# A change to a kernel

A Trainium2 kernel in raw Bass. Each change is traced through the code before it is run; then its result is given, and at the end why.

## The inputs

From the reference program:

~~~python
kernel_name = 'mk_early_fusion_embed_d1_tok_img1024_r4_af8871'
~~~

The reference program's inputs, by name, type and shape:

~~~text
x: float32 [32, 96, 96, 3]
x_txt: int32 [32, 32]
L0_tok_W_proj: float32 [256, 768]
L0_tok_b_proj: float32 [256]
L0_tok_pos_emb: float32 [36, 256]
L0_txt_weights: float32 [1026, 256]
L0_attn_W_x: float32 [512, 256]
L0_attn_b_x: float32 [512]
L0_attn_W_g: float32 [512, 256]
L0_attn_b_g: float32 [512]
L0_attn_conv_w: float32 [512, 1, 3]
L0_attn_conv_b: float32 [512]
L0_attn_A_raw: float32 [512, 16]
L0_attn_B_ssm: float32 [512, 16]
L0_attn_C_ssm: float32 [512, 16]
L0_attn_W_dt: float32 [512, 256]
L0_attn_b_dt: float32 [512]
L0_attn_W_out: float32 [256, 512]
L0_attn_b_out: float32 [256]
L0_attn_ln_g: float32 [256]
L0_attn_ln_b: float32 [256]
L0_ffn_router_w: float32 [4, 256]
L0_ffn_rn_g: float32 [256]
L0_ffn_rn_b: float32 [256]
L0_ffn_w1: float32 [4, 256, 512]
L0_ffn_ln_g: float32 [4, 512]
L0_ffn_ln_b: float32 [4, 512]
L0_ffn_w2: float32 [4, 512, 256]
L0_ffn_on_g: float32 [256]
L0_ffn_on_b: float32 [256]
~~~

## The kernel

This version passes the check below. Parts that the changes do not touch are left out, as marked.

~~~python
from contextlib import ExitStack
import concourse.bass as bass
from concourse import mybir
F32 = mybir.dt.float32
F32R = mybir.dt.float32r
I32 = mybir.dt.int32
U32 = mybir.dt.uint32
ALU = mybir.AluOpType
ACT = mybir.ActivationFunctionType
AX = mybir.AxisListType.X
P = 128
def build_kernel(nc, ins, out):
    B, IMG, _, CH = ins["x"].shape
    LT = ins["x_txt"].shape[1]
    D, PD = ins["L0_tok_W_proj"].shape
    PS = 16
    HP = IMG // PS
    LI = HP * HP
    L = LI + LT
    H, S = ins["L0_attn_A_raw"].shape
    E, _, HF = ins["L0_ffn_w1"].shape
    N = L * B
    NT = N // P
    TPT = P // B
    PARTS = [range(0, 8), range(8, NT)]
    NTI = LI // TPT
    DC, HC = D // P, H // P
    EPS = 1e-5
    BLOCKS = [(n, min(512, N - n)) for n in range(0, N, 512)]
    NB = len(BLOCKS)
    GB = B // 2
    ROWS = GB * HP
    CK = PD // P
    KT = CK // 2
    PWC = PS * CH
    NH0 = NT - NTI
    QN, QH = 16, H // HC // 16
    QC = QH * HC
    NBLK = [(2 * P * len(t) + E * (P - 1)) // P for t in PARTS]
    FIRST = [0, NBLK[0]]
    STRIDE = [len(t) + 1 for t in PARTS]
    NONE = [E * n for n in STRIDE]
    NK = sum(NBLK)
    TAB = (max(NBLK) + 3) // 4 * 4
    DEEP = 8
    FILL = 11
    FILLS = sum((n + FILL) // FILL for n in NONE)
    DX = D + 2
    LR = (L + 15) // 16 * 16
    stack = ExitStack()
    with stack:
        def sb(name, shape, dt=F32):
            return stack.enter_context(nc.sbuf_tensor(name, shape, dt))
        sems = {}
        def sem(name):
            if name not in sems:
                sems[name] = stack.enter_context(nc.semaphore(name))
            return sems[name]
        ident = sb("ident", [P, P])
# ... lines 60 to 64 left out
        rowid = sb("rowid", [P, 1])
# ... lines 66 to 117 left out
        rsum = sb("rsum", [P, NT])
        mA = sb("mA", [2, 1])
        mB = sb("mB", [2, 1])
        slot = sb("slot", [P, NT, 2], U32)
        base = (nc.sbuf_base + 63) // 64 * 64
        def at(name, shape, offset, dt=F32):
            return nc.alloc_sbuf_tensor_at(name, shape, dt, offset=offset)
        def size(*shape):
            n = 4
            for s in shape:
                n *= s
            return (n + 63) // 64 * 64
        def place(start, end, *wanted):
            got = []
            for name, shape, *dt in wanted:
                got.append(at(name, shape, start, *dt))
                start += size(*shape[1:])
            assert start <= end, (wanted[-1][0], start, end)
            return got
        R1 = base
        R2 = R1 + 2 * size(DC, N)
        R3 = R2 + 6 * size(DC, H)
        R4 = R3 + size(5 * N + 4 * B)
        R5 = R4 + size(P, L) + 2 * size(P, B)
        R6 = R5 + 3 * size(L * QC)
        R7 = R6 + size(2, D) + size(D) + 64
        TOP = nc.sbuf_usable_end
        xT_hi, xT_lo = place(R1, R2, ("xT_hi", [P, DC, N], F32R), ("xT_lo", [P, DC, N], F32R))
        h1, x2s = place(R1, R3, ("h1", [P, NT, D]), ("x2s", [P, NT, DX]))
        y, U2 = place(R4, R5, ("y", [P, P, L]), ("U2", [L, 2, P, B]))
        (gb1,) = place(R4 + 3 * size(B, L), R4 + 4 * size(B, L), ("gb1", [P, N]))
        WT = place(R2, R3, *[(f"WT{w}_{v}", [P, DC, H], F32R) for w in ("dt", "x", "g") for v in ("hi", "lo")])
        WT = [WT[0:2], WT[2:4], WT[4:6]]
        AUX = R1 + size(NT, D) + size(NT, DX)
        assert AUX >= R2
        Wo, zjunk, rwt, w1_lo, w1_hi, w2, ong_b, onb_b, ysb, before, beats, ties, ranks, lastk, etab, rowr, toid, tally, sl0, sl1, sl = place(
            AUX, R4, ("Wo", [P, HC, D]), ("zjunk", [P, 2, D]), ("rwt", [E, D]), ("w1_lo", [P, E, DC, HF], F32R),
            ("w1_hi", [P, E, DC, HF], F32R), ("w2", [P, E, HC, D]), ("ong_b", [P, D]), ("onb_b", [P, D]), ("ysb", [P, 2, D]), ("before", [P, E, E]), ("beats", [P, 5, E, E]),
            ("ties", [P, 5, E, E]), ("ranks", [P, 5, E]), ("lastk", [P, 4, E]), ("etab", [1, 48], I32),
            ("rowr", [1, 48], I32), ("toid", [P, 8], U32), ("tally", [P, NT + 2, E]),
            ("sl0", [P, 5, E]), ("sl1", [P, 2, 5]), ("sl", [P, 2, 5, E]))
        RAW = AUX + size(HC, D) + size(2, D) + size(D)
        assert AUX + size(HC, D) + size(2, D) + size(D) <= R2 + 2 * size(DC, H) and RAW + size(E, DC, HF) <= R3
        w1raw = at("w1raw", [P, E, DC, HF], RAW)
        XI, pT_lo1, pT_hi, WpT_hi, WpT_lo, Wpr, Wr0, Wr1, Wr2 = place(
            R3, R5, ("XI", [ROWS, 2, HP, PD]), ("pT_lo1", [P, KT, LI, B], F32R), ("pT_hi", [P, CK, LI, B], F32R),
            ("WpT_hi", [P, CK, D], F32R), ("WpT_lo", [P, CK, D], F32R), ("Wpr", [P, DC, PD]), ("Wr0", [P, HC, D]),
            ("Wr1", [P, HC, D]), ("Wr2", [P, HC, D]))
        Wr = [Wr0, Wr1, Wr2]
        pT_lo = [at("pT_lo0", [P, 2 * DC, N], R1, F32R), pT_lo1]
        ur, hb, gb0 = place(R3, R4, ("ur", [P, 2, N + 2 * B]), ("hb", [P, 2, N]), ("gb0", [P, N]))
        gb = [gb0, gb1]
        posD, tabl, tabl_hi, tabl_lo = place(
            R2 + 4 * size(DC, H), R3, ("posD", [B, LT, B], F32R), ("tabl", [LT + 2, D]), ("tabl_hi", [LT + 2, D], F32R),
            ("tabl_lo", [LT + 2, D], F32R))
        spt, spj = place(R4, R5, ("spt", [P, 4, 512]), ("spj", [P, 2, 512]))
        yT, r1, h0r, xb, xg, bT_hi, bT_lo, hn = place(
            R4 + size(P, L), R5, ("yT", [P, 2, HC, P]),
            ("r1", [P, 4, D]), ("h0r", [P, 4, D]), ("xb", [P, 3, D]), ("xg", [P, 4, DX]), ("bT_hi", [P, 2, DC, P], F32R),
            ("bT_lo", [P, 2, DC, P], F32R), ("hn", [P, 2, HF]))
        got, acc = place(R4, R4 + size(P, L), ("got", [P, DEEP, 2, D]), ("acc", [P, DEEP, D]))
        OH, posb, posb_hi, posb_lo, sel, h0s, xs, tok, tf, zrow = place(
            R5, R6, ("OH", [LT + 2, LT * B], F32R), ("posb", [LI, D]), ("posb_hi", [LI, D], F32R), ("posb_lo", [LI, D], F32R),
            ("sel", [LI, LI, B], F32R), ("h0s", [P, NH0, D]), ("xs", [P, 2, D]), ("tok", [B, LT], I32), ("tf", [B, 8, LT]),
            ("zrow", [QN, (L - 1) * QC // 4]))
        bpb = at("bpb", [LI, D], R5 + size(LT * B) + 2 * size(D))
        (Eb,) = place(R5, R6, ("Eb", [P, HC, L, S]))
        Tb = (place(R5, R6, *[(f"Tb{i}", [LR, L, QC]) for i in range(3)])
              + place(R4 + 2 * size(B, L), R4 + 3 * size(B, L), ("Tb3", [LR, L, QC]))
              + place(R1, R2, *[(f"Tb{i}", [LR, L, QC]) for i in range(4, 8)]))
        TOEP = [0, 1, 2, 3, 0, 1, 2, 3, 0, 1, 2, 4, 5, 6, 7, 0]
        toep_use = lambda q: TOEP[:q].count(TOEP[q]) + 1
        (hr,) = place(R5, R6, ("hr", [P, 3, HC, P]))
        (bo_hl,) = place(AUX + size(HC, D) + size(2, D), R3, ("bo_hl", [2, D], F32R))
        (xT2,) = place(R6, R7, ("xT2", [P, DC, P]))
        (zpad,) = place(R6 + size(H), R7, ("zpad", [P, DX]))
        ones2, ebk = place(R6 + size(H), R7, ("ones2", [2, P], F32R), ("ebk", [P, NK]))
        (busy,) = place(R6, R7, ("busy", [P, 512], F32R))
        (Kk,) = place(R6, TOP, ("Kk", [P, HC, L]))
        (kt,) = place(R6, TOP, ("kt", [LR, QN, QC]))
        Wor = place(R6, TOP, ("Wor0", [P, H]), ("Wor1", [P, H]))
        vec_rows, araw, bcs, amat, atmp, adt, wmix, winv, kio = place(
            R7, TOP, ("vec_rows", [52, P]), ("araw", [P, HC, S]), ("bcs", [P, 2, HC, S]), ("amat", [P, HC, S]),
            ("atmp", [P, HC, S]), ("adt", [P, HC, S]), ("wmix", [P, HC, S]), ("winv", [P, HC, S]), ("kio", [P, L]))
        gsel, past, picked, part_gb, kth, rowf = place(
            R7, TOP, ("gsel", [P, NK, 2, HC]), ("past", [P, E - 1, TAB]), ("picked", [P, E - 1, TAB]),
            ("part_gb", [P, TAB, 2, HC]), ("kth", [P, TAB]), ("rowf", [1, 2, TAB]))
        bo = zjunk[0:2, 1, :]
        h0d = nc.dram_tensor("h0_spill", [NT, P, D], F32).ap()
        xsd = [nc.dram_tensor(f"sorted_x{p}", [(NONE[p] + 1) * P, DX], F32).ap() for p in range(2)]
        yd = nc.dram_tensor("expert_y", [2 * N + NK * P, D], F32).ap()
        kpd = nc.dram_tensor("ssm_kernels", [QN, LR + L - 1, QC], F32).ap()
        bank = [stack.enter_context(nc.psum_tensor(f"bank{i}", [P, 512], F32)) for i in range(8)]
        x = ins["x"]
        img = x.rearrange("(g b) (hp py) w c -> g (b hp) py (w c)", g=2, py=PS)
        w_dram = [ins[n].rearrange("(c p) d -> p c d", p=P) for n in ("L0_attn_W_dt", "L0_attn_W_x", "L0_attn_W_g")]
        def rows(name):
            a = ins[name]
            while len(a.shape) > 1:
                a = a.rearrange("a b -> (a b)")
            return a.rearrange("(r p) -> r p", p=P)
        def vecs(name):
            first = 0
            for n in VECS:
                count = rows(n).shape[0]
                if n == name:
                    return first, count
                first += count
        VECS = ["L0_attn_b_x", "L0_attn_b_g", "L0_attn_b_dt", "L0_attn_conv_b", "L0_ffn_rn_g", "L0_ffn_rn_b",
                "L0_ffn_ln_g", "L0_ffn_ln_b"]
        NV = sum(rows(n).shape[0] for n in VECS)
        bx0, bg0, bdt0, cb0, rng0, rnb0, lng0, lnb0 = (vecs(n)[0] for n in VECS)
        state = lambda n: ins[n].rearrange("(c p) s -> p c s", p=P)
        TILE_ORDER = list(range(NTI, NT)) + list(range(NTI))
        BLOCK_ORDER = [3, 4, 0, 1, 2]
        H0_OUT = [(0, NH0), (NH0, NH0 + 3), (NH0 + 3, NH0 + 6), (NH0 + 6, NT)]
        def ready_tiles(nb):
            t0, t1 = BLOCKS[nb][0] // P, (BLOCKS[nb][0] + BLOCKS[nb][1]) // P
            return 1 + max(TILE_ORDER.index(t) for t in range(t0, t1))
        PREP = [("pos", 0), ("pos", 1), ("vec",)] + [("wp", c) for c in range(0, CK, 2)]
        IMAGES = [("img", half, g, wp) for g in range(2) for wp in range(HP) for half in range(2)]
        WEIGHTS = [("w", w, dc) for w in range(3) for dc in range(DC)]
        A_RING = PREP + IMAGES + WEIGHTS
        LAST_IMAGES = (len(PREP) + len(IMAGES) - 2, len(PREP) + len(IMAGES) - 1)
        A_STEPS = [("ring", q) for q in range(len(PREP))]
        ahead = list(range(len(PREP), len(A_RING)))
        for k in range(NT + 3):
            A_STEPS += [(f"a{s + 1}", TILE_ORDER[k - s]) for s in (3, 2, 1, 0) if 0 <= k - s < NT]
            count = 3 if k < NH0 else 1
            A_STEPS += [("ring", q) for q in ahead[:count]]
            ahead = ahead[count:]
# ... lines 249 to 251 left out
        FB = [list(range(i, min(i + 2, NT))) for i in range(0, NT, 2)]
# ... lines 253 to 260 left out
        RG = [range(0, 4), range(4, 8), range(8, 12), range(12, NT)]
# ... lines 262 to 264 left out
        RUN = 0.1
        HEAD = PARTS[0].stop // 2
        STARTS = dict(tiles=((-228.34, 36.22), (-51.95, 71.10)), blocks=((49.05, 19.06), (417.37, 19.11)),
                      sums=((579.34, 113.82), (1443.32, 34.88)))
        BY_TILE = ["h0in", "yT", "xb", "h0b", "out", "x2T", "lgm", "gat", "fin"]
        BY_GROUP = ["lg", "sel", "rank"]
        BY_PART = ["table", "rel", "wts"]
        BLOCKWISE = ["load", "b1", "b2", "rs", "b3", "b4", "regs"]
        SUMS = ["gat", "fin", "c1w", "c1", "c1s", "c2"]
        AT = {
# ... lines 275 to 305 left out
        def order(who):
            steps = []
            for kind in AT[who]:
                count = NK if kind in BLOCKWISE else NT if kind in BY_TILE + ["scat"] else len(RG) if kind in BY_GROUP else E if kind == "w1s" else 2 if kind in BY_PART else len(FB)
                steps += [(kind, i) for i in range(count) if kind != "regs" or (i - FIRST[block_part(i)]) % 8 == 0]
            return sorted(steps, key=lambda s: place_of(who, *s))
        CONSTS_AT = 8
        AHEAD = 4
        SV = 2 * QN // HC
# ... lines 315 to 317 left out
        def woven(j, nbs):
            v0 = SV * (j - 2)
            return [s for nb in nbs for s in proj(j, [nb]) + ssm(v0 + min(2 * nb, SV), v0 + min(2 * nb + 2, SV))]
        LATE = 2 * SV
        C_STEPS = (proj(1, range(NB)) + turns(0) + [("kT",)] + proj(2, range(NB)) + ssm(0, 4) + turns(1)
# ... lines 323 to 326 left out
        C_RING = [s for s in C_STEPS if s[0] not in ("proj", "ssm")]
        quads = lambda a: a.rearrange("p (m q) -> p q m", q=HC)
        def reached(nb, lag):
            n0, w = BLOCKS[nb]
            return max(0, n0 - lag * B), (N if nb == NB - 1 else n0 + w - lag * B)
        def c_reader(q):
            kind = C_RING[q][0]
            turn = kind == "uT" and (C_RING[q][1] < HC - 1 or C_RING[q][2] % 2 == 0)
            return "act" if kind == "wo" or turn else "dve"
        def y_reader(v):
            return "dve" if v >= LATE and v % 2 else "act"
        def y_read(v):
            who = y_reader(v)
            return who, sum(y_reader(k) == who for k in range(v + 1))
        def c_read(q):
            who = c_reader(q)
            return who, sum(c_reader(k) == who for k in range(q + 1))
        def store(eng, i):
            if aside(i):
                eng.wait_ge(sem("result_pool"), sum(1 for t in range(i + 1) if aside(t)))
            else:
                eng.wait_ge(sem("result"), sum(1 for t in range(i + 1) if not aside(t)))
            eng.dma_start(out[:, TPT * i:TPT * (i + 1), :].rearrange("b t d -> t b d"), acc[:, i % DEEP, :]).then_inc(
                sem(f"out_stored{i % DEEP}"), 16)
        def h0_out(eng):
            for n in range(len(H0_OUT)):
                eng.wait_ge(sem(f"h0_stored{n}"), 32 if n == len(H0_OUT) - 1 else 16)
        def split3(pe, out_ap, a_hi, a_lo, b_hi, b_lo, start, stop):
            pe.matmul(out_ap, a_hi, b_hi, start=start, stop=False)
            pe.matmul(out_ap, a_hi, b_lo, start=False, stop=False)
            return pe.matmul(out_ap, a_lo, b_hi, start=False, stop=stop)
        def copy_b(act, o, i, bias):
            return act.activation(o, i, ACT.Identity, bias=bias)
        def log1p(act, q):
            w = BLOCKS[BLOCK_ORDER[q // HC]][1]
            act.wait_ge(sem("dt_exp"), q + 1)
            act.activation(spt[:, q % 4, 0:w], spt[:, q % 4, 0:w], ACT.Ln, bias=onec[:]).then_inc(sem("dt_ln"), 1)
        def patches(ps):
            return ps[:, 0:KT * ROWS].rearrange("p (k b hp) -> p k hp b", k=KT, hp=HP)
        def patches_hi(half, g, wp):
            return pT_hi[:].rearrange("p c (hp wp) b -> p c hp wp b", wp=HP)[
                :, half * KT:(half + 1) * KT, :, wp, g * GB:(g + 1) * GB]
        def lo_chunk(c):
            return pT_lo[0][:, c, 0:LI * B] if c < KT else pT_lo1[:, c - KT].rearrange("p t b -> p (t b)")
        def patches_lo(half, g, wp):
            a = pT_lo[0][:, 0:KT, 0:LI * B] if half == 0 else pT_lo1[:].rearrange("p c t b -> p c (t b)")
            return a.rearrange("p c (hp wp b) -> p c hp wp b", hp=HP, wp=HP)[:, :, :, wp, g * GB:(g + 1) * GB]
        def turned(eng, step, who):
            q = C_RING.index(step)
            if c_reader(q) != who:
                return
            _, j, k = step
            eng.wait_ge(sem("c_ps"), q + 1)
            if j >= 2:
                eng.wait_ge(sem("ssm_mm"), SV * (j - 1))
            dst = U2[:, j % 2, :, 4 * k:4 * k + 4]
            src = bank[4 + q % 2][0:L, :].rearrange("p (b h) -> p h b", b=4)
            ins_ = (eng.activation(dst, src, ACT.Identity) if who == "act" else eng.tensor_copy(dst, src))
            ins_.then_inc(sem(f"c_read_{who}"), 1)
        def spread(a, w):
            return a.rearrange("p (t o) -> p t o", o=1).broadcast_to([P, w, E])
        block = stack.enter_context(nc.Block())
        @block.sync
        def _(sp):
            sp.dma_start(tok[:], ins["x_txt"]).then_inc(sem("tok_in"), 16)
            at_row = 0
            for n in VECS:
                a = rows(n)
                sp.dma_start(vec_rows[at_row:at_row + a.shape[0], :], a).then_inc(sem("vecs_in"), 16)
                at_row += a.shape[0]
            sp.dma_start(tabl[:], ins["L0_txt_weights"][0:LT + 2, :]).then_inc(sem("table_in"), 16)
            for g in range(2):
                for wp in range(HP):
# ... lines 400 to 403 left out
            for n, (m0, m1) in enumerate(H0_OUT):
                sp.wait_ge(sem("h0_copied"), m1)
                t0 = TILE_ORDER[m0]
                if m0 % NH0 + m1 - m0 <= NH0:
                    sp.dma_start(h0d[t0:t0 + m1 - m0].rearrange("t p d -> p t d"),
                                 h0s[:, m0 % NH0:m0 % NH0 + m1 - m0, :]).then_inc(sem(f"h0_stored{n}"), 16)
                else:
                    cut = NH0 - m0 % NH0
                    sp.dma_start(h0d[t0:t0 + cut].rearrange("t p d -> p t d"),
                                 h0s[:, m0 % NH0:, :]).then_inc(sem(f"h0_stored{n}"), 16)
                    sp.dma_start(h0d[t0 + cut:t0 + m1 - m0].rearrange("t p d -> p t d"),
                                 h0s[:, 0:m1 - m0 - cut, :]).then_inc(sem(f"h0_stored{n}"), 16)
                if n == 0:
                    for k in range(2):
# ... lines 418 to 427 left out
            for p in range(2):
                for n0 in range(0, NONE[p] + 1, FILL):
                    n = min(FILL, NONE[p] + 1 - n0)
                    sp.dma_start(xsd[p][n0 * P:(n0 + n) * P, :].rearrange("(n q) d -> q n d", q=P),
                                 zpad[:].rearrange("q (o d) -> q o d", o=1).broadcast_to([P, n, DX])).then_inc(
                                     sem("xs_zeroed"), 16)
            sp.wait_ge(sem("kt_ready"), 2)
# ... lines 435 to 438 left out
            for q in range(QN):
# ... lines 440 to 447 left out
                if q == 3:
# ... lines 449 to 454 left out
                    for n in range(2):
                        sp.dma_start(bo[n:n + 1, :], ins["L0_attn_b_out"].rearrange("(o d) -> o d", o=1)).then_inc(sem("small_in"), 16)
            for e in range(E):
                sp.dma_start(w1raw[:, e], ins["L0_ffn_w1"][e].rearrange("(c p) h -> p c h", p=P)).then_inc(
# ... lines 459 to 486 left out
                            sp.wait_ge(sem(f"y_stored{n}"), 16 * len(range(n, last, 2)))
                        sp.wait_ge(sem("yT_ps"), NT)
                    if i >= DEEP:
                        sp.wait_ge(sem("cmb"), i - DEEP + 1)
                    sp.dma_start(got[:, i % DEEP], yd[2 * i * P:2 * (i + 1) * P, :].rearrange("(p n) d -> p n d", n=2)).then_inc(
                        sem(f"got_in{i % DEEP}"), 16)
                elif kind == "fin":
                    store(sp, i)
            for k in range(DEEP):
                sp.wait_ge(sem(f"out_stored{k}"), 16 * len(range(k, NT, DEEP)))
        @block.gpsimd
        def _(pool):
            pool.memset(busy[:].bitcast(F32), 1.0).then_inc(sem("busy"), 1)
            pool.memset(ident[:], 0.0).then_inc(sem("ident"), 1)
            pool.wait_ge(sem("ident"), 1)
            pool.affine_select(out=ident[:], in_=ident[:], compare_op=ALU.not_equal, fill=1.0, base=0,
                               pattern=[[-1, P]], channel_multiplier=1).then_inc(sem("ident"), 1)
            pool.iota(rowid[:], pattern=[[0, 1]], base=0, channel_multiplier=1,
                      allow_small_or_imprecise_dtypes=True).then_inc(sem("consts"), 1)
            pool.iota(tf[:, 7, :], pattern=[[1, LT]], base=0, channel_multiplier=0,
                      allow_small_or_imprecise_dtypes=True).then_inc(sem("consts"), 1)
            pool.memset(zrow[:], 0.0).then_inc(sem("consts"), 1)
            pool.memset(zpad[:], 0.0).then_inc(sem("zpad"), 1)
            pool.wait_ge(sem("zpad"), 1)
            pool.memset(zpad[:, D:D + 1], float(4 * N * P)).then_inc(sem("zpad"), 1)
            pool.memset(epsc[:], EPS).then_inc(sem("consts"), 1)
            pool.memset(onec[:], 1.0).then_inc(sem("consts"), 1)
            pool.iota(kio[:], pattern=[[-1, L]], base=L - 1, channel_multiplier=0,
                      allow_small_or_imprecise_dtypes=True).then_inc(sem("consts"), 1)
            for p in range(2):
                pool.iota(ebase[:, p, :], pattern=[[STRIDE[p] * P, E]], base=0, channel_multiplier=0,
                          allow_small_or_imprecise_dtypes=True).then_inc(sem("sort_consts"), 1)
            pool.iota(eids[:], pattern=[[1, E]], base=1, channel_multiplier=0,
                      allow_small_or_imprecise_dtypes=True).then_inc(sem("sort_consts"), 1)
            pool.memset(onem[:], 1.0).then_inc(sem("sort_consts"), 1)
            pool.memset(tri[:], 1.0).then_inc(sem("sort_consts"), 1)
            pool.memset(mA[:], 1.0).then_inc(sem("sort_consts"), 1)
            pool.memset(mB[:], 0.0).then_inc(sem("sort_consts"), 1)
            pool.wait_ge(sem("sort_consts"), 7)
            pool.affine_select(out=tri[:], in_=tri[:], compare_op=ALU.is_gt, fill=0.0, base=0, pattern=[[1, P]],
                               channel_multiplier=-1).then_inc(sem("sort_consts"), 1)
            pool.affine_select(out=mA[:], in_=mA[:], compare_op=ALU.is_ge, fill=0.0, base=0, pattern=[[0, 1]],
                               channel_multiplier=-1).then_inc(sem("sort_consts"), 1)
            pool.affine_select(out=mB[:], in_=mB[:], compare_op=ALU.is_ge, fill=1.0, base=0, pattern=[[0, 1]],
                               channel_multiplier=-1).then_inc(sem("sort_consts"), 1)
            linked = [0]
            def link(ins_):
                linked[0] += 1
                ins_.then_inc(sem("pool_link"), 1)
                pool.wait_ge(sem("pool_link"), linked[0])
            def mark(ins_):
                linked[0] += 1
                ins_.then_inc(sem("pool_link"), 1)
            pool.wait_ge(sem("kernel_sum"), HC)
            pool.wait_ge(sem("c_ps"), len(C_RING))
            pool.wait_ge(sem("xs_zeroed"), 16 * FILLS)
            pool.memset(ones2[:].bitcast(F32), 1.0).then_inc(sem("block_consts"), 1)
            pool.iota(kth[:], pattern=[[1, TAB]], base=0, channel_multiplier=0,
                      allow_small_or_imprecise_dtypes=True).then_inc(sem("block_consts"), 1)
# ... lines 546 to 549 left out
            for p in range(2):
                pool.iota(tally[:, PARTS[p].start + p, :], pattern=[[STRIDE[p] * P, E]], base=0, channel_multiplier=0,
                          allow_small_or_imprecise_dtypes=True).then_inc(sem("block_consts"), 1)
            pool.iota(spare[:], pattern=[[P, NK]], base=2 * N, channel_multiplier=1,
                      allow_small_or_imprecise_dtypes=True).then_inc(sem("block_consts"), 1)
            pool.wait_ge(sem("ssm_mm"), 2 * QN)
# ... lines 556 to 558 left out
            for kind, i in order("pool"):
# ... lines 560 to 563 left out
                elif kind == "scat":
# ... lines 565 to 567 left out
                    for n in range(2):
                        pool.indirect_dma_start(xsd[p], bass.IndirectOffsetOnAxis(ap=slot[:, i, n:n + 1], axis=0),
                                                x2s[:, i, :], None).then_inc(sem("scattered"), 16)
                elif kind == "table":
                    n, f = NBLK[i], FIRST[i]
# ... lines 573 to 604 left out
                elif kind == "b1":
# ... lines 606 to 611 left out
                    link(pool.tensor_scalar(toidf[:], ids[:, 1:2], ebk[:, i:i + 1], ids[:, 0:1], ALU.is_equal, ALU.add))
                    pool.tensor_scalar(toid[:, i % 8:i % 8 + 1], toidf[:], spare[:, i:i + 1], None, ALU.min).then_inc(sem("toid"), 1)
                elif kind == "b4":
                    pool.wait_ge(sem("toid"), i + 1)
                    pool.wait_ge(sem("yo"), i + 1)
                    pool.indirect_dma_start(yd, bass.IndirectOffsetOnAxis(ap=toid[:, i % 8:i % 8 + 1], axis=0),
                                            ysb[:, i % 2, :], None).then_inc(sem(f"y_stored{i % 2}"), 16)
        @block.tensor
        def _(pe):
# ... lines 621 to 635 left out
            def warm(ps, count):
                for _ in range(count):
                    pe.matmul(ps[:], busy[:, 0:P], busy[:], start=True, stop=True)
            pe.wait_ge(sem("busy"), 1)
            warm(bank[0], 16)
            pe.wait_ge(sem("ident"), 2)
            for step in A_STEPS:
                if step[0] == "ring":
# ... lines 644 to 655 left out
                    elif kind == "pos":
                        pe.wait_ge(sem("posb"), 2)
                        k = rest[0]
                        mm = pe.matmul(ps[0:LT + 2, :], ones_b[:, 0:LT + 2],
# ... lines 660 to 680 left out
                elif step[0] == "a1":
# ... lines 682 to 686 left out
                    if i >= NTI:
                        pe.wait_ge(sem("posb"), 9)
                        pe.wait_ge(sem("posb"), 7)
                        at_i = OH[:, (i - NTI) * P:(i - NTI + 1) * P]
                        pe.matmul(ps, at_i, tabl_hi[:], start=True, stop=False)
                        mm = pe.matmul(ps, at_i, tabl_lo[:], start=False, stop=True)
                    else:
                        pe.wait_ge(sem("posb"), 5)
                        pe.wait_ge(sem("a_read"), len(PREP) + len(IMAGES))
                        for c in range(CK):
# ... lines 697 to 732 left out
            def idle(ps, count):
                for _ in range(count):
                    pe.matmul(ps[:], WT[0][0][:, 0, 0:P], WT[0][0][:, 0, :], start=True, stop=True)
# ... lines 736 to 807 left out
            def fill(ps, count):
                for _ in range(count):
                    pe.matmul(ps[:], w1_hi[:, 0, 0, 0:P], w1_hi[:, 0, 0, :], start=True, stop=True)
            FILLS = {("yT", 13): 2, ("out", 13): 3, ("x2T", 10): 7, ("yT", 14): 7, ("lgm", 11): 2, ("yT", 15): 2}
            expert = {}
            for kind, i in order("pe"):
# ... lines 814 to 827 left out
                elif kind == "out":
# ... lines 829 to 834 left out
                    if i == 0:
                        pe.wait_ge(sem("router"), 2 + 2 * DC)
                        pe.wait_ge(sem("block_consts"), 1)
                    pe.matmul(ps, ones2[:], bo_hl[:], start=False, stop=True).then_inc(sem("out_mm"), 1)
                elif kind == "x2T":
                    pe.wait_ge(sem("x2"), i + 1)
# ... lines 841 to 923 left out
        def _(act):
            act.dma_start(Wpr[:], ins["L0_tok_W_proj"].rearrange("(c p) d -> p c d", p=P)).then_inc(sem("wp_in"), 16)
            act.dma_start(araw[:], state("L0_attn_A_raw")).then_inc(sem("araw_in"), 16)
            act.dma_start(posb[:], ins["L0_tok_pos_emb"]).then_inc(sem("pos_in"), 16)
            act.dma_start(bpb[:], ins["L0_tok_b_proj"].partition_broadcast(LI)).then_inc(sem("pos_in"), 16)
            def copy(o, i):
                return act.activation(o, i, ACT.Identity)
# ... lines 931 to 936 left out
            for step in A_STEPS:
# ... lines 938 to 957 left out
                if kind == "a1":
                    act.wait_ge(sem("h0_ps"), m + 1)
                    if m >= NH0:
                        act.wait_ge(sem(f"h0_stored{(m - NH0) // NH0}"), 16)
                        act.wait_ge(sem("x"), m - NH0 + 1)
                    copy(h0s[:, m % NH0, :], bank[4 + m % 2][:, 0:D]).then_inc(sem("h0_copied"), 1)
                elif kind == "a3":
                    act.wait_ge(sem("mv0"), m + 1)
# ... lines 966 to 970 left out
            def u_parts(j, nb):
                n0, w = BLOCKS[nb]
                c = j * NB + nb
                act.wait_ge(sem("u_mm"), c + 1)
                if j >= 2:
                    act.wait_ge(sem("mixed"), NB * (j - 1))
                copy_b(act, ur[:, j % 2, B + n0:B + n0 + w], bank[c % 2][:, 0:w], vec[:, bx0 + j:bx0 + j + 1])
                if j >= 2:
                    act.wait_ge(sem("c_ps"), 1 + max(q for q, s in enumerate(C_RING) if s[0:2] == ("uT", j - 2)))
                act.activation(hb[:, j % 2, n0:n0 + w], bank[c % 2][:, 0:w], ACT.Identity, scale=ncw[:, j, 1:2],
                               bias=vb[:, j:j + 1]).then_inc(sem("v_init"), 1)
            def gate(j, nb):
                n0, w = BLOCKS[nb]
                c = j * NB + nb
                act.wait_ge(sem("g_mm"), c + 1)
                act.activation(gb[j % 2][:, n0:n0 + w], bank[2 + c % 2][:, 0:w], ACT.Sigmoid, bias=nbg[:, j:j + 1],
                               scale=-1.0).then_inc(sem("gate"), 1)
            def time_steps(first, end):
                act.preload_act_table_set("natural_log_exp_and_others")
                for q in range(first, end):
                    w = BLOCKS[BLOCK_ORDER[q // HC]][1]
                    act.wait_ge(sem("dt_capped"), q + 1)
                    act.activation(spt[:, q % 4, 0:w], spt[:, q % 4, 0:w], ACT.Exp).then_inc(sem("dt_exp"), 1)
                    if q > first:
                        log1p(act, q - 1)
                log1p(act, end - 1)
# ... lines 997 to 1123 left out
        def _(dve):
            linked = [0]
            def link(ins_):
                linked[0] += 1
                ins_.then_inc(sem("dve_link"), 1)
                dve.wait_ge(sem("dve_link"), linked[0])
            def mark(ins_):
                linked[0] += 1
                ins_.then_inc(sem("dve_link"), 1)
                return linked[0]
            def need(n):
                dve.wait_ge(sem("dve_link"), n)
            def signal(ins_, name, n):
                ins_.then_inc(sem(name), 1)
                dve.wait_ge(sem(name), n)
            dve.wait_ge(sem("tok_in"), 16)
            dve.wait_ge(sem("consts"), 6)
            jp = tf[:, 7, :]
            link(dve.tensor_copy(tf[:, 0, :], tok[:]))
            link(dve.tensor_scalar(tf[:, 1, :], tf[:, 0, :], 1.0, None, ALU.not_equal))
            link(dve.tensor_tensor_scan(tf[:, 2, :], tf[:, 1, :], tf[:, 1, :], 1.0, ALU.mult, ALU.mult))
            link(dve.scalar_tensor_tensor(tf[:, 3, :], tf[:, 0, :], 4.0, jp, ALU.is_equal, ALU.mult))
            link(dve.tensor_tensor_scan(tf[:, 4, :], tf[:, 3, :], tf[:, 3, :], 0.0, ALU.max, ALU.max))
            link(dve.tensor_tensor(tf[:, 5, :], jp, tf[:, 4, :], ALU.subtract))
            link(dve.scalar_tensor_tensor(tf[:, 6, :], tf[:, 5, :], 1.0, tf[:, 2, :], ALU.add, ALU.mult))
            link(dve.tensor_scalar(tf[:, 5, :], tf[:, 6, :], 1.0, None, ALU.add))
            dve.wait_ge(sem("ident"), 2)
            dve.tensor_tensor(posD[:], tf[:, 5, :].rearrange("p (j o) -> p j o", o=1).broadcast_to([B, LT, B]),
                              ident[0:B, 0:B].rearrange("p (o b) -> p o b", o=1).broadcast_to([B, LT, B]),
                              ALU.mult).then_inc(sem("posb"), 1)
            dve.memset(ones_b[:].bitcast(F32), 1.0).then_inc(sem("posb"), 1)
            dve.wait_ge(sem("araw_in"), 16)
            dve.tensor_scalar(atmp[:], araw[:], 40.0, None, ALU.min).then_inc(sem("a_capped"), 1)
            dve.tensor_copy(sel[:], ident[0:LI, 0:LI].rearrange("p (t o) -> p t o", o=1).broadcast_to([LI, LI, B])
                            ).then_inc(sem("posb"), 1)
            dve.wait_ge(sem("pos_in"), 32)
            link(dve.tensor_tensor(posb[:], posb[:], bpb[:], ALU.add))
            signal(dve.tensor_copy(posb_hi[:], posb[:]), "posb", 4)
            dve.tensor_tensor(posb_lo[:], posb[:], posb_hi[:].bitcast(F32), ALU.subtract).then_inc(sem("posb"), 1)
            dve.wait_ge(sem("table_in"), 16)
            signal(dve.tensor_copy(tabl_hi[:], tabl[:]), "posb", 6)
            dve.tensor_tensor(tabl_lo[:], tabl[:], tabl_hi[:].bitcast(F32), ALU.subtract).then_inc(sem("posb"), 1)
            for step in A_STEPS:
                if step[0] == "ring":
                    q = step[1]
                    kind, *rest = A_RING[q]
                    ps = bank[q % 4]
                    dve.wait_ge(sem("a_ps"), q + 1)
                    if kind == "vec":
                        dve.tensor_copy(vec[:, 0:NV], ps[:, 0:NV]).then_inc(sem("a_read"), 1)
                    elif kind == "wp":
                        c = rest[0]
                        dve.wait_ge(sem("wp_hi"), c // 2 + 1)
                        dve.tensor_tensor(WpT_lo[:, c:c + 2, :].rearrange("p c e -> p (c e)"), ps[:],
                                          WpT_hi[:, c:c + 2, :].rearrange("p c e -> p (c e)").bitcast(F32),
                                          ALU.subtract).then_inc(sem("a_read"), 1)
                    elif kind == "pos":
                        k = rest[0]
                        dve.wait_ge(sem("consts"), 6)
                        signal(dve.tensor_scalar(OH[:, k * 512:(k + 1) * 512], ps[0:LT + 2, :], rowid[0:LT + 2, :], None,
                                                 ALU.is_equal), "posb", 8 + k)
                        dve.sem_inc(sem("a_read"), 1)
                    elif kind == "w":
                        w, dc = rest
                        dve.wait_ge(sem("w_hi"), w * DC + dc + 1)
                        dve.tensor_tensor(WT[w][1][:, dc, :], ps[:], WT[w][0][:, dc, :].bitcast(F32), ALU.subtract
                                          ).then_inc(sem("a_read"), 1)
                    else:
                        half, g, wp = rest
                        dve.wait_ge(sem("img_hi"), q - len(PREP) + 1)
                        dve.tensor_tensor(
                            patches_lo(half, g, wp), patches(ps), patches_hi(half, g, wp).bitcast(F32),
                            ALU.subtract).then_inc(sem("a_read"), 1)
                    continue
                if step[0] == "dt":
                    continue
                kind, i = step
                m = TILE_ORDER.index(i)
                if kind == "a2":
                    dve.wait_ge(sem("h0_copied"), m + 1)
                    link(dve.bn_stats(bst[:], h0s[:, m % NH0, :]))
                    signal(dve.bn_aggr(mv0[:, i, :], bst[:]), "mv0", m + 1)
                elif kind == "a3":
                    dve.wait_ge(sem("sd0"), m + 1)
                    link(dve.reciprocal(rs0[:, i:i + 1], sd0[:, i:i + 1]))
                    if m >= 2:
                        dve.wait_ge(sem("xT_ps"), m - 1)
                    dve.tensor_scalar(xs[:, m % 2, :], h0s[:, m % NH0, :], mv0[:, i, 0:1], rs0[:, i:i + 1], ALU.subtract,
                                      ALU.mult).then_inc(sem("x"), 1)
                elif kind == "a4":
                    dve.wait_ge(sem("xT_hi"), m + 1)
                    dve.tensor_tensor(xT_lo[:, :, i * P:(i + 1) * P],
                                      bank[6 + m % 2][:, 0:D].rearrange("p (c n) -> p c n", c=DC),
                                      xT_hi[:, :, i * P:(i + 1) * P].bitcast(F32), ALU.subtract).then_inc(sem("xT"), 1)
            dve.wait_ge(sem("xT_ps"), NT)
            dve.wait_ge(sem("a_ps"), len(A_RING))
            dve.wait_ge(sem("x"), NT)
            dve.scalar_tensor_tensor(nmr0[:], mv0[:, :, 0], -1.0, rs0[:], ALU.mult, ALU.mult).then_inc(sem("conv_consts"), 1)
            dve.wait_ge(sem("small_in"), 80)
            dve.tensor_scalar(nbg[:], vec[:, bg0:bg0 + HC], -1.0, None, ALU.mult).then_inc(sem("conv_consts"), 1)
            link(dve.tensor_scalar(ncw[:], cw[:], -1.0, None, ALU.mult))
            link(dve.tensor_scalar(ncw[:, :, 1], cw[:, :, 1], -1.0, 1.0, ALU.mult, ALU.add))
            dve.sem_inc(sem("conv_consts"), 1)
            link(dve.tensor_tensor(vb[:], vec[:, bx0:bx0 + HC], ncw[:, :, 1], ALU.mult))
            dve.tensor_tensor(vb[:], vb[:], vec[:, cb0:cb0 + HC], ALU.subtract).then_inc(sem("conv_consts"), 1)
            for k in range(2):
                dve.memset(ur[:, k].rearrange("p (a c) -> p a c", c=B)[:, ::N // B + 1, :], 0.0).then_inc(sem("conv_consts"), 1)
            def convolve(j, nb):
                c, (a, b) = j * NB + nb, reached(nb, 1)
                dve.wait_ge(sem("v_init"), c + 1)
                dve.wait_ge(sem("gate"), c + 1)
                u, v = ur[:, j % 2], hb[:, j % 2, a:b]
                link(dve.scalar_tensor_tensor(v, u[:, a:b], ncw[:, j, 0:1], v, ALU.mult, ALU.add))
                link(dve.scalar_tensor_tensor(v, u[:, 2 * B + a:2 * B + b], ncw[:, j, 2:3], v, ALU.mult, ALU.add))
                link(dve.tensor_tensor(v, v, gb[j % 2][:, a:b], ALU.mult))
                dve.tensor_tensor(v, u[:, B + a:B + b], v, ALU.subtract).then_inc(sem("mixed"), 1)
            def capped(q):
                w, j = BLOCKS[BLOCK_ORDER[q // HC]][1], q % HC
                dve.wait_ge(sem("dt_mm"), q + 1)
                dve.tensor_scalar(spt[:, q % 4, 0:w], bank[4 + q % 4][:, 0:w], vec[:, bdt0 + j:bdt0 + j + 1], 40.0,
                                  ALU.add, ALU.min).then_inc(sem("dt_capped"), 1)
            def taken(k):
                w, j = BLOCKS[BLOCK_ORDER[k // HC]][1], k % HC
                dve.wait_ge(sem("dt_ln"), k + 1)
                if k >= 2:
                    dve.wait_ge(sem("dt_read"), k - 1)
                dve.scalar_tensor_tensor(spj[:, k % 2, 0:w], bank[4 + k % 4][:, 0:w], vec[:, bdt0 + j:bdt0 + j + 1],
                                         spt[:, k % 4, 0:w], ALU.add, ALU.max,
                                         accum_out=dts[:, j, k // HC:k // HC + 1]).then_inc(sem("dt_read"), 1)
# ... lines 1253 to 1274 left out
            link(dve.tensor_scalar(dtc[:], dt1[:], 1.0 / N, 0.001, ALU.mult, ALU.max))
            link(dve.tensor_scalar(dt1[:], dtc[:], 2.0, None, ALU.min))
            dve.tensor_tensor(adt[:], amat[:], dt1[:].rearrange("p (c o) -> p c o", o=1).broadcast_to([P, HC, S]),
                              ALU.mult).then_inc(sem("adt"), 1)
            h0_out(dve)
# ... lines 1280 to 1282 left out
            for j in range(HC):
                dve.tensor_tensor(Eb[:, j], adt[:, j].rearrange("p (o s) -> p o s", o=1).broadcast_to([P, L, S]),
                                  kio[:].rearrange("p (k o) -> p k o", o=1).broadcast_to([P, L, S]),
                                  ALU.mult).then_inc(sem("adt"), 1)
            def kernel_sum(j):
                if j == 0:
                    dve.wait_ge(sem("a_exp"), 3)
                    link(dve.scalar_tensor_tensor(wmix[:], wmix[:], 1.0, winv[:], ALU.subtract, ALU.mult))
                    link(dve.tensor_tensor(wmix[:], wmix[:], bcs[:, 0], ALU.mult))
                    link(dve.tensor_tensor(wmix[:], wmix[:], bcs[:, 1], ALU.mult))
                dve.wait_ge(sem("powers"), j + 1)
                link(dve.tensor_tensor(Eb[:, j], Eb[:, j], wmix[:, j].rearrange("p (o s) -> p o s", o=1).broadcast_to([P, L, S]),
                                       ALU.mult))
                dve.reduce_sum(Kk[:, j, :], Eb[:, j], AX).then_inc(sem("kernel_sum"), 1)
            for j in range(HC):
                kernel_sum(j)
            for step in C_STEPS:
# ... lines 1300 to 1308 left out
                            sem("kt_ready"), 1)
                        dve.wait_ge(sem("kt_ready"), 2)
                        dve.sem_inc(sem("c_read_dve"), 1)
                elif step[0] == "uT":
                    turned(dve, step, "dve")
                elif step[0] == "rw":
                    q = C_RING.index(step)
                    dve.wait_ge(sem("c_ps"), q + 1)
                    signal(dve.tensor_copy(rwT[:].rearrange("p c e -> p (c e)"), bank[4 + q % 2][:, 0:DC * E]), "router", 1)
                    dve.sem_inc(sem("c_read_dve"), 1)
                    for dc in range(DC):
                        dve.tensor_copy(zjunk[:, 0, dc * P:(dc + 1) * P],
                                        vec[:, rnb0 + dc:rnb0 + dc + 1].broadcast_to([P, P])).then_inc(sem("router"), 1)
                        dve.tensor_scalar(rg[:, dc, :], rwT[:, dc, :], vec[:, rng0 + dc:rng0 + dc + 1], None,
                                          ALU.mult).then_inc(sem("router"), 1)
                elif step[0] == "cbc":
                    q = C_RING.index(step)
                    dve.wait_ge(sem("c_ps"), q + 1)
                    dve.tensor_copy(cbc[:], bank[4 + q % 2][:, 0:E]).then_inc(sem("c_read_dve"), 1)
                    dve.wait_ge(sem("small_in"), 160)
                    dve.wait_ge(sem("sort_consts"), 10)
                    link(dve.tensor_copy(bo_hl[:], bo))
                    link(dve.tensor_tensor(bo, bo, bo_hl[:].bitcast(F32), ALU.subtract))
                    link(dve.tensor_scalar(bo, bo, mB[:], None, ALU.mult))
                    dve.scalar_tensor_tensor(bo_hl[:], bo_hl[:].bitcast(F32), mA[:], bo, ALU.mult, ALU.add).then_inc(
                        sem("router"), 1)
                elif step[0] == "ssm" and y_reader(step[1]) == "dve":
                    v = step[1]
                    dve.wait_ge(sem("ssm_mm"), v + 1)
                    dve.tensor_copy(y[:, 4 * v:4 * v + 4, :].rearrange("p k t -> p (k t)"), bank[6 + v % 2][:, 0:4 * L]).then_inc(
                        sem("y_dve"), 1)
            for kind, i in order("dve"):
                if kind == "out":
                    dve.wait_ge(sem("out_mm"), i + 1)
                    dve.wait_ge(sem("xb"), i + 1)
                    if i >= 4:
                        dve.wait_ge(sem("h1"), i - 3)
                    dve.tensor_tensor(r1[:, i % 4, :], bank[out_bank(i)][:, 0:D], xb[:, i % 3, :],
                                      ALU.add).then_inc(sem("r1"), 1)
                elif kind == "ln1a":
                    at_ = []
                    for t in FB[i]:
                        dve.wait_ge(sem("r1"), t + 1)
                        at_.append(mark(dve.bn_stats(bst1[:, t % 2], r1[:, t % 4, :])))
                    for n, t in enumerate(FB[i]):
                        need(at_[n])
                        dve.bn_aggr(mv1[:, t, :], bst1[:, t % 2]).then_inc(sem("mv1"), 1)
                elif kind == "ln1b":
# ... lines 1357 to 1359 left out
                    at_ = [mark(dve.scalar_tensor_tensor(r1[:, t % 4, :], r1[:, t % 4, :], mv1[:, t, 0:1], lng_b[:],
                                                         ALU.subtract, ALU.mult)) for t in tiles]
                    for n, t in enumerate(tiles):
                        need(at_[n])
# ... lines 1364 to 1383 left out
                elif kind == "lg":
# ... lines 1385 to 1390 left out
                    link(dve.tensor_tensor(lg[:, ts, :], lg[:, ts, :],
                                           cbc[:].rearrange("p (o e) -> p o e", o=1).broadcast_to([P, w, E]), ALU.add))
                elif kind == "sel":
                    ts, w = slice(RG[i].start, RG[i].stop), len(RG[i])
                    if i == 0:
# ... lines 1396 to 1404 left out
                    link(dve.reduce_sum(ranks[:, 0:w], beats[:, 0:w], AX))
                    dve.tensor_scalar(chosen[:, ts, :], ranks[:, 0:w], 2.0, None, ALU.is_lt).then_inc(sem("chosen"), 1)
                    dve.tensor_scalar(first[:, ts, :], ranks[:, 0:w], 0.0, None, ALU.is_equal).then_inc(sem("chosen"), 1)
                    dve.tensor_scalar(second[:, ts, :], ranks[:, 0:w], 1.0, None, ALU.is_equal).then_inc(sem("chosen"), 1)
                elif kind == "rank":
                    p, ts, w, ps = part_of(RG[i][0]), slice(RG[i].start, RG[i].stop), len(RG[i]), router_bank(i)
# ... lines 1411 to 1429 left out
                elif kind == "table":
# ... lines 1431 to 1443 left out
                    for e in range(E - 1):
                        dve.tensor_scalar(past[:, e, 0:n], kth[:, 0:n], upto[:, e:e + 1], None, ALU.is_ge).then_inc(
                            sem("past"), 1)
                    dve.wait_ge(sem("past"), E - 1 + E * i)
# ... lines 1448 to 1457 left out
                elif kind == "rel":
                    t0, t1 = PARTS[i].start, PARTS[i].stop
                    ts, w = slice(t0, t1), t1 - t0
                    link(dve.tensor_reduce(rsum[:, ts], lg[:, ts, :], AX, ALU.max))
                    dve.tensor_tensor(gx[:, ts, :], lg[:, ts, :], spread(rsum[:, ts], w), ALU.subtract).then_inc(
                        sem("logit_rel"), 1)
                elif kind == "wts":
# ... lines 1465 to 1477 left out
                elif kind == "w1s":
                    dve.wait_ge(sem("w1_hi"), i + 1)
                    dve.tensor_tensor(w1_lo[:, i], w1raw[:, i], w1_hi[:, i].bitcast(F32), ALU.subtract).then_inc(
                        sem("w1_split"), 1)
                elif kind == "b1":
                    dve.wait_ge(sem("bT_hi"), i + 1)
                    dve.tensor_tensor(bT_lo[:, i % 2], bank[0][:, 0:D].rearrange("p (c n) -> p c n", c=DC),
                                      bT_hi[:, i % 2].bitcast(F32), ALU.subtract).then_inc(sem("bT"), 1)
                elif kind == "b2":
                    dve.wait_ge(sem("hid_mm"), i + 1)
# ... lines 1488 to 1533 left out
def kernel(**inputs):
# ... lines 1535 to 1539 left out
    for name, value in inputs.items():
        a = _np.ascontiguousarray(value)
        arrays[f"in_{name}_dram"] = a
        ins[name] = nc.dram_tensor(f"in_{name}_dram", a.shape, mybir.dt.from_np(a.dtype), kind="ExternalInput").ap()
    batch, seq = inputs["x"].shape[0], 36 + inputs["x_txt"].shape[1]
    out = nc.dram_tensor("out_0_dram", (batch, seq, inputs["L0_tok_W_proj"].shape[0]), F32, kind="ExternalOutput").ap()
# ... lines 1546 to 1549 left out
~~~

## The check

Each version is built for the chip and then run in the instruction-level simulator with its race detector on. The run must end, and the outputs must be finite and agree with the reference within bounds. A version can fail by a data race, a semaphore race, a deadlock, NaN or inf, wrong values, a read of memory that it has not written, or a refusal by the build. The simulator fills memory that was never written with NaN and refuses most reads of bytes that still belong to an earlier tile.

## Change 1, to the kernel above

~~~diff
--- before.py
+++ after.py
@@ -168,8 +168,8 @@
         ur, hb, gb0 = place(R3, R4, ("ur", [P, 2, N + 2 * B]), ("hb", [P, 2, N]), ("gb0", [P, N]))
         gb = [gb0, gb1]
         posD, tabl, tabl_hi, tabl_lo = place(
-            R2 + 4 * size(DC, H), R3, ("posD", [B, LT, B], F32R), ("tabl", [LT + 2, D]), ("tabl_hi", [LT + 2, D], F32R),
-            ("tabl_lo", [LT + 2, D], F32R))
+            R2 + 4 * size(DC, H), R3, ("posD", [B, LT, B], F32R), ("tabl", [LT + 2, D]), ("tabl_hi", [P, D], F32R),
+            ("tabl_lo", [P, D], F32R))
         spt, spj = place(R4, R5, ("spt", [P, 4, 512]), ("spj", [P, 2, 512]))
         yT, r1, h0r, xb, xg, bT_hi, bT_lo, hn = place(
             R4 + size(P, L), R5, ("yT", [P, 2, HC, P]),
@@ -177,10 +177,10 @@
             ("bT_lo", [P, 2, DC, P], F32R), ("hn", [P, 2, HF]))
         got, acc = place(R4, R4 + size(P, L), ("got", [P, DEEP, 2, D]), ("acc", [P, DEEP, D]))
         OH, posb, posb_hi, posb_lo, sel, h0s, xs, tok, tf, zrow = place(
-            R5, R6, ("OH", [LT + 2, LT * B], F32R), ("posb", [LI, D]), ("posb_hi", [LI, D], F32R), ("posb_lo", [LI, D], F32R),
-            ("sel", [LI, LI, B], F32R), ("h0s", [P, NH0, D]), ("xs", [P, 2, D]), ("tok", [B, LT], I32), ("tf", [B, 8, LT]),
+            R5, R6, ("OH", [P, LT * B], F32R), ("posb", [LI, D]), ("posb_hi", [P, D], F32R), ("posb_lo", [P, D], F32R),
+            ("sel", [P, LI, B], F32R), ("h0s", [P, NH0, D]), ("xs", [P, 2, D]), ("tok", [B, LT], I32), ("tf", [B, 8, LT]),
             ("zrow", [QN, (L - 1) * QC // 4]))
-        bpb = at("bpb", [LI, D], R5 + size(LT * B) + 2 * size(D))
+        bpb = at("bpb", [LI, D], R5 + size(LT * B) + 3 * size(D) + size(LI * B) + size(NH0 - 1, D))
         (Eb,) = place(R5, R6, ("Eb", [P, HC, L, S]))
         Tb = (place(R5, R6, *[(f"Tb{i}", [LR, L, QC]) for i in range(3)])
               + place(R4 + 2 * size(B, L), R4 + 3 * size(B, L), ("Tb3", [LR, L, QC]))
@@ -188,10 +188,10 @@
         TOEP = [0, 1, 2, 3, 0, 1, 2, 3, 0, 1, 2, 4, 5, 6, 7, 0]
         toep_use = lambda q: TOEP[:q].count(TOEP[q]) + 1
         (hr,) = place(R5, R6, ("hr", [P, 3, HC, P]))
-        (bo_hl,) = place(AUX + size(HC, D) + size(2, D), R3, ("bo_hl", [2, D], F32R))
+        (bo_hl,) = place(AUX + size(HC, D) + size(2, D), R3, ("bo_hl", [P, D], F32R))
         (xT2,) = place(R6, R7, ("xT2", [P, DC, P]))
         (zpad,) = place(R6 + size(H), R7, ("zpad", [P, DX]))
-        ones2, ebk = place(R6 + size(H), R7, ("ones2", [2, P], F32R), ("ebk", [P, NK]))
+        ones2, ebk = place(R6 + size(H), R7, ("ones2", [P, P], F32R), ("ebk", [P, NK]))
         (busy,) = place(R6, R7, ("busy", [P, 512], F32R))
         (Kk,) = place(R6, TOP, ("Kk", [P, HC, L]))
         (kt,) = place(R6, TOP, ("kt", [LR, QN, QC]))
@@ -505,6 +505,8 @@
                       allow_small_or_imprecise_dtypes=True).then_inc(sem("consts"), 1)
             pool.iota(tf[:, 7, :], pattern=[[1, LT]], base=0, channel_multiplier=0,
                       allow_small_or_imprecise_dtypes=True).then_inc(sem("consts"), 1)
+            for t in (OH, tabl_hi, tabl_lo, sel, posb_hi, posb_lo):
+                pool.memset(t[:].bitcast(F32), 0.0).then_inc(sem("rows_zeroed"), 1)
             pool.memset(zrow[:], 0.0).then_inc(sem("consts"), 1)
             pool.memset(zpad[:], 0.0).then_inc(sem("zpad"), 1)
             pool.wait_ge(sem("zpad"), 1)
@@ -1154,15 +1156,16 @@
             dve.memset(ones_b[:].bitcast(F32), 1.0).then_inc(sem("posb"), 1)
             dve.wait_ge(sem("araw_in"), 16)
             dve.tensor_scalar(atmp[:], araw[:], 40.0, None, ALU.min).then_inc(sem("a_capped"), 1)
-            dve.tensor_copy(sel[:], ident[0:LI, 0:LI].rearrange("p (t o) -> p t o", o=1).broadcast_to([LI, LI, B])
+            dve.wait_ge(sem("rows_zeroed"), 6)
+            dve.tensor_copy(sel[0:LI], ident[0:LI, 0:LI].rearrange("p (t o) -> p t o", o=1).broadcast_to([LI, LI, B])
                             ).then_inc(sem("posb"), 1)
             dve.wait_ge(sem("pos_in"), 32)
             link(dve.tensor_tensor(posb[:], posb[:], bpb[:], ALU.add))
-            signal(dve.tensor_copy(posb_hi[:], posb[:]), "posb", 4)
-            dve.tensor_tensor(posb_lo[:], posb[:], posb_hi[:].bitcast(F32), ALU.subtract).then_inc(sem("posb"), 1)
+            signal(dve.tensor_copy(posb_hi[0:LI], posb[:]), "posb", 4)
+            dve.tensor_tensor(posb_lo[0:LI], posb[:], posb_hi[0:LI].bitcast(F32), ALU.subtract).then_inc(sem("posb"), 1)
             dve.wait_ge(sem("table_in"), 16)
-            signal(dve.tensor_copy(tabl_hi[:], tabl[:]), "posb", 6)
-            dve.tensor_tensor(tabl_lo[:], tabl[:], tabl_hi[:].bitcast(F32), ALU.subtract).then_inc(sem("posb"), 1)
+            signal(dve.tensor_copy(tabl_hi[0:LT + 2], tabl[:]), "posb", 6)
+            dve.tensor_tensor(tabl_lo[0:LT + 2], tabl[:], tabl_hi[0:LT + 2].bitcast(F32), ALU.subtract).then_inc(sem("posb"), 1)
             for step in A_STEPS:
                 if step[0] == "ring":
                     q = step[1]
@@ -1180,7 +1183,7 @@
                     elif kind == "pos":
                         k = rest[0]
                         dve.wait_ge(sem("consts"), 6)
-                        signal(dve.tensor_scalar(OH[:, k * 512:(k + 1) * 512], ps[0:LT + 2, :], rowid[0:LT + 2, :], None,
+                        signal(dve.tensor_scalar(OH[0:LT + 2, k * 512:(k + 1) * 512], ps[0:LT + 2, :], rowid[0:LT + 2, :], None,
                                                  ALU.is_equal), "posb", 8 + k)
                         dve.sem_inc(sem("a_read"), 1)
                     elif kind == "w":
@@ -1327,10 +1330,11 @@
                     dve.tensor_copy(cbc[:], bank[4 + q % 2][:, 0:E]).then_inc(sem("c_read_dve"), 1)
                     dve.wait_ge(sem("small_in"), 160)
                     dve.wait_ge(sem("sort_consts"), 10)
-                    link(dve.tensor_copy(bo_hl[:], bo))
-                    link(dve.tensor_tensor(bo, bo, bo_hl[:].bitcast(F32), ALU.subtract))
+                    link(dve.memset(bo_hl[:].bitcast(F32), 0.0))
+                    link(dve.tensor_copy(bo_hl[0:2], bo))
+                    link(dve.tensor_tensor(bo, bo, bo_hl[0:2].bitcast(F32), ALU.subtract))
                     link(dve.tensor_scalar(bo, bo, mB[:], None, ALU.mult))
-                    dve.scalar_tensor_tensor(bo_hl[:], bo_hl[:].bitcast(F32), mA[:], bo, ALU.mult, ALU.add).then_inc(
+                    dve.scalar_tensor_tensor(bo_hl[0:2], bo_hl[0:2].bitcast(F32), mA[:], bo, ALU.mult, ALU.add).then_inc(
                         sem("router"), 1)
                 elif step[0] == "ssm" and y_reader(step[1]) == "dve":
                     v = step[1]
~~~

### Trace

**Step 1, hunks in order.**
- `tabl_hi`, `tabl_lo`: LT+2 partitions become P.
- `OH`, `posb_hi`, `posb_lo`, `sel`: partitions become P. `bpb` moves to a new offset.
- `bo_hl`, `ones2`: 2 partitions become P.
- Pool: six memsets of 0.0, each incrementing the new semaphore `rows_zeroed`.
- DVE start: a wait for `rows_zeroed` 6, and writes restricted to `[0:LI]` or `[0:LT + 2]`.
- DVE "pos" step: `OH[0:LT + 2, ...]`.
- DVE "cbc" step: a linked memset of `bo_hl`, then work on `[0:2]`.

**Step 2, numbers.** `seq = 36 + LT` gives LI=36. Two `OH` blocks of 512 give LT*B=1024. Five blocks and a last group of at most 5 tiles fit B=32, LT=32: L=68, N=2176, NT=17, NTI=9, NH0=8. `WpT_hi[:, c:c+2]` against a 512-wide bank gives D=256, and `WT[..][:, dc, :]` against a bank gives H=512, so DC=2, HC=4.

**Step 3, space.** `place` adds up `shape[1:]` only, so a larger partition count moves no offset and adds no bytes. All asserts stand. `bpb` is placed with `at`, handled next.

**Step 4, does the moved `bpb` land on something live?** Its old offset, R5+4096+2048, was `posb_lo`. The early memset of `posb_lo` would have hit the DMA there, so a move, or a wait before the DMA, is needed. The new offset is 4096 + 3*1024 (posb, posb_hi, posb_lo) + 4608 (sel) + 7*1024. `h0s` starts at R5+11776, so `bpb` is exactly `h0s[:, 7, :]`. None of the six memsets covers those bytes. The first other writer is ACT, `copy(h0s[:, m % NH0, :], ...)` at m=7, behind `h0_ps` ≥ 8. Tile m=7 is a text tile (i=16), and PE had waited `posb` ≥ 9 before it. DVE makes the ninth increment in the "pos" step k=1, long after `link(dve.tensor_tensor(posb[:], posb[:], bpb[:], ALU.add))` had completed. That read in turn waited `pos_in` 32, so the DMA had landed. The chain DMA, DVE, PE, ACT covers the alias.

Early DMAs write `tok`, `vec_rows`, `tabl`, `Wpr`, `araw`, `posb`, `bpb`, the image tiles and the weight tiles `Wr`. `tabl` is 1024 bytes just before `tabl_hi`; `posb` is just before `posb_hi`; `tok` and `tf` come after `xs`; `Wpr`, `Wr` and `XI` are in R3..R5; `vec_rows` and `araw` are beyond R7. Nothing intersects the six ranges.

**Step 6, memset against the DVE writes.** Each memset adds 1, and six tensors are listed, so `rows_zeroed` ends at 6 and the wait needs all. First trip: `sel[0:LI]` is written after that wait. Middle: `posb_hi[0:LI]`, `posb_lo[0:LI]`. Last: `tabl_lo[0:LT + 2]`, then `OH[0:LT + 2, 0:512]` and `512:1024`. All follow the wait in the DVE stream. DVE had also waited `consts` 6. The inserted memsets increment another name, so `consts` still has rowid, tf, zrow, epsc, onec, kio: six. Pool waits for nothing of DVE's here, so no cycle forms.

**Step 7, `posb` counts.** posD 1, ones_b 2, sel 3, posb_hi 4 (signalled), posb_lo 5, tabl_hi 6 (signalled), tabl_lo 7, OH 8 and 9. Unchanged. PE waits 9 for text tiles and 5 for image tiles. Both thresholds exceed 3, and sel's increment already follows `rows_zeroed`, so partitions 34..127 and 36..127 are ordered for PE as well.

**Step 8, matmul shapes.** Text: `at_i` is `OH[:, 128 columns]`, now 128×128, and `tabl_hi[:]` is 128×256; K agrees at 128. Rows 34..127 are zero on both sides, so the sum keeps its value. The image matmul of `sel` with `posb_hi` is in the left-out lines; both tensors grew alike, and their printed contents past row 36 are zero. Memset through `.bitcast(F32)` is the form already printed for `busy` and `ones_b`, on Pool and DVE, with an fp32-size element. All slices start at partition 0, so two-input DVE operations share a quadrant.

**Step 9, later reuse of these bytes.** `WT[2][1]` covers `tabl`, `tabl_hi`, `tabl_lo` on all partitions. Its DVE writer waits `a_ps` q+1 for a weight step, after six PREP and 24 image ring steps. `A_STEPS` puts m=7's a1 in trip 7; by then 8*3 = 24 ring steps were queued, all of them images, and weights come later. PE finishes matmuls in program order, says the Trainium skill's tensor engine page, so the wider table read is over. `Eb` in R5 was a 128-partition overwrite already; DVE waits `xT_ps` NT and the h0 stores before it.

**Step 10, does `bo_hl` on 128 partitions hit live data?** AUX = R1 + 17408 + 17600 = R2+192. `bo_hl` sits at AUX+4096+2048 = R2+6336, up to R2+7360: exactly `rwt`, with `w1raw` starting at its end. `rwt` is read for the "rw" ring step, and DVE waited that step's `c_ps` and the later cbc one. The rows past `rwt` hold old `WT[0][1]` (dt_lo, R2+4096..8192). The dt matmuls ended before DVE took them through `dt_mm` in `capped`. The filler `idle` reads `WT[0][0][:, 0, :]`, R2..R2+2048, clear of it. `bo` is in `zjunk`, before `bo_hl`.

**Step 11, the order inside "cbc".** The memset is linked, then the copy into `[0:2]` is linked, the subtraction linked, the scaling linked, then the final operation increments `router`. `link` counts by a Python counter, so one more link shifts later values consistently. `router` reaches 1 + 4 + 1 = 6, PE's `2 + 2 * DC`.

**Step 12, `ones2` on 128 partitions.** It lies at R6+2048, 512 bytes, over `zpad` and `Wor1`. The Pool memset follows `kernel_sum` HC, `c_ps` len(C_RING) and `xs_zeroed` 16*FILLS. `zpad` is read only by those fill DMAs, and `Wor1` by the wo ring steps that `c_ps` covers. `busy`, `xT2`, `Kk`, `kt` end by R6+2048. `ebk` starts at +512 as before. The product is ones by (two live rows and 126 zero rows), so `bo` is added unchanged, with no NaN from unwritten rows.

**Step 13, weighing.** Every widened operand has a writer for its added rows, ordered before the matmul. The riskiest new access is the `bpb` DMA into `h0s` slot 7, closed by PE's wait for `posb` 9 ahead of the m=7 copy; next is the 128-row `bo_hl` memset over dt_lo, closed by `c_ps` and `dt_mm`. The left-out image matmul lines are the remaining uncertainty. The forecast is a pass.

Verdict before the run: it passes the check (chance of passing: 88 in 100).

### Result

The version passed the check. It also gave the right result on a Trainium2 chip.

## Why change 1 passed

A near version failed with a data race:

~~~text
RaceCondition: Single-core race (core 0)
WRITE(bpb_123) without proper synchronization with prior op WRITE(posb_lo_116) which is Pool instruction #16, but this WRITE is only synchronized with Pool instructions through #4. The current op is SDMA packets on HWDGE queue of Activation (qActDynamicHW) engines 0,1,2,3,4,5,6,7,8,9,10,11 (#3 on engine 0).
Prior Instruction I-1022 :  PL Memset out=[dt.float32@posb_lo_116_set:[[256, 128], [1, 256]]] mode=Const constant=0  update:S[rows_zeroed]++1
[cut]
~~~

From that version to this one:

~~~diff
--- before.py
+++ after.py
@@ -181,5 +181,5 @@
             ("sel", [P, LI, B], F32R), ("h0s", [P, NH0, D]), ("xs", [P, 2, D]), ("tok", [B, LT], I32), ("tf", [B, 8, LT]),
             ("zrow", [QN, (L - 1) * QC // 4]))
-        bpb = at("bpb", [LI, D], R5 + size(LT * B) + 2 * size(D))
+        bpb = at("bpb", [LI, D], R5 + size(LT * B) + 3 * size(D) + size(LI * B) + size(NH0 - 1, D))
         (Eb,) = place(R5, R6, ("Eb", [P, HC, L, S]))
         Tb = (place(R5, R6, *[(f"Tb{i}", [LR, L, QC]) for i in range(3)])
~~~

The easiest place to break was the early `bpb` load. In the passing kernel `bpb` shares its bytes with `posb_lo`: R5 + 4096 + 2048 is where `posb_lo` starts. That was safe there because the only writer of `posb_lo` was DVE. Its write came after `dve.wait_ge(sem("pos_in"), 32)` and after the linked read of `bpb`.

The change adds a Pool memset of `posb_lo`, while the ACT queue issues the `bpb` DMA with no printed wait before it. The near version kept the old offset. Its message names this pair: WRITE(bpb_123) against Pool's memset of posb_lo_116, with the DMA synchronized with Pool only through #4.

The line that keeps this version right is `size(LT * B) + 3 * size(D) + size(LI * B) + size(NH0 - 1, D)`. It puts `bpb` at R5 + 18944, which is `h0s[:, 7, :]`, outside all six memsets. ACT's copy for m=7 first writes that slot. It waits `h0_ps` 8, and PE waited `posb` 9 before that text tile. DVE raises `posb` to 9 only after the linked read of `bpb`.

The rule comes from the code and the message: a DMA load with no wait before it may share bytes with another engine's accesses only where the two are ordered, and for `bpb` here that means accesses ordered after it.

The trace in hindsight. The forecast was right. Step 4 decided it: it found that the memset of `posb_lo` would hit the DMA at the old offset, put the new one on slot 7 of `h0s`, and closed that alias through `posb` 9 and `h0_ps` 8. Step 9 has a false count: "by then 8*3 = 24 ring steps were queued". The `a1` step of trip 7 precedes that trip's ring steps, so 7*3 = 21 were queued before it. These are still all images, and its finding stands. Step 8 left the image matmul to unseen lines; the pass settles that doubt in the simulator, and the correct chip run supports it there.

To carry over. When a new early memset covers a buffer, look for every differently named tensor placed at the same bytes, above all one loaded by a DMA that waits for nothing. If that tensor is moved, trace the first writer of its new bytes back to its last read.
